# A change to a kernel

A Trainium2 kernel in raw Bass. Each change is traced through the code before it is run; then its result is given, and at the end why.

## The inputs

From the reference program:

~~~python
kernel_name = 'mk_perceiver_d4_seqx_r4_0a58b2'
~~~

The reference program's inputs, by name, type and shape:

~~~text
x: float32 [1, 128, 256]
ctx_768: float32 [1, 12544, 192]
mask_BxS2_bf1: bool [1, 12544]
L0_xattn_Wq: float32 [256, 256]
L0_xattn_Wk: float32 [192, 256]
L0_xattn_Wv: float32 [192, 256]
L0_xattn_Wo: float32 [256, 256]
L0_attn_W_qkv: float32 [768, 256]
L0_attn_b_qkv: float32 [768]
L0_attn_W_out: float32 [256, 256]
L0_attn_b_out: float32 [256]
L0_attn_W_gate: float32 [256, 256]
L0_attn_b_gate: float32 [256]
L0_attn_scale_gain: float32 [11, 16]
L0_attn_W_qscale: float32 [11, 16]
L0_attn_identity_bypass: float32 [16]
L0_ffn_gate_w: float32 [8, 256]
L0_ffn_w_gate: float32 [8, 1024, 256]
L0_ffn_w_up: float32 [8, 1024, 256]
L0_ffn_w_down: float32 [8, 256, 1024]
L1_xattn_Wq: float32 [256, 256]
L1_xattn_bq: float32 [256]
L1_xattn_Wk: float32 [192, 256]
L1_xattn_bk: float32 [256]
L1_xattn_Wv: float32 [192, 256]
L1_xattn_bv: float32 [256]
L1_xattn_Wo: float32 [256, 256]
L1_xattn_bo: float32 [256]
L1_attn_w_qkv: float32 [256, 768]
L1_attn_wo: float32 [256, 256]
L1_attn_lambda_q1: float32 [16]
L1_attn_lambda_q2: float32 [16]
L1_attn_lambda_k1: float32 [16]
L1_attn_lambda_k2: float32 [16]
L1_attn_norm_w: float32 [16, 16]
L1_ffn_router_w: float32 [8, 256]
L1_ffn_w1: float32 [8, 1024, 256]
L1_ffn_b1: float32 [8, 1024]
L1_ffn_w2: float32 [8, 256, 1024]
L1_ffn_b2: float32 [8, 256]
L2_xattn_Wq: float32 [256, 256]
L2_xattn_bq: float32 [256]
L2_xattn_Wk: float32 [192, 256]
L2_xattn_bk: float32 [256]
L2_xattn_Wv: float32 [192, 256]
L2_xattn_bv: float32 [256]
L2_xattn_Wo: float32 [256, 256]
L2_xattn_bo: float32 [256]
L2_attn_wq: float32 [256, 256]
L2_attn_wk: float32 [256, 256]
L2_attn_wv: float32 [256, 256]
L2_attn_wo: float32 [256, 256]
L2_ffn_Ws: float32 [256, 8]
L2_ffn_bs: float32 [8]
L2_ffn_W1: float32 [8, 256, 1024]
L2_ffn_b1: float32 [8, 1024]
L2_ffn_W2: float32 [8, 1024, 256]
L2_ffn_b2: float32 [8, 256]
L3_xattn_Wq: float32 [256, 1024]
L3_xattn_Wk: float32 [192, 1024]
L3_xattn_Wv: float32 [192, 1024]
L3_xattn_Wo: float32 [1024, 256]
L3_xattn_bo: float32 [256]
L3_xattn_q_down: float32 [256, 32]
L3_xattn_q_up: float32 [32, 1024]
L3_xattn_q_alpha: float32 [1]
L3_xattn_k_down: float32 [192, 32]
L3_xattn_k_up: float32 [32, 1024]
L3_xattn_k_alpha: float32 [1]
L3_xattn_v_down: float32 [192, 32]
L3_xattn_v_up: float32 [32, 1024]
L3_xattn_v_alpha: float32 [1]
L3_xattn_o_down: float32 [1024, 32]
L3_xattn_o_up: float32 [32, 256]
L3_xattn_o_alpha: float32 [1]
L3_xattn_Wk_ipa: float32 [192, 1024]
L3_xattn_Wv_ipa: float32 [192, 1024]
L3_attn_w_q: float32 [16, 64, 256]
L3_attn_w_k: float32 [16, 64, 256]
L3_attn_w_v: float32 [16, 64, 256]
L3_attn_w_o: float32 [1024, 256]
L3_ffn_Wg: float32 [256, 8]
L3_ffn_W1: float32 [8, 256, 1024]
L3_ffn_b1: float32 [8, 1024]
L3_ffn_W2: float32 [8, 1024, 256]
L3_ffn_b2: float32 [8, 256]
L3_ffn_Ws1: float32 [256, 1024]
L3_ffn_bs1: float32 [1024]
L3_ffn_Ws2: float32 [1024, 256]
L3_ffn_bs2: float32 [256]
~~~

## The kernel

This version passes the check below. Parts that the changes do not touch are left out, as marked.

~~~python
from contextlib import ExitStack
import numpy as np
import concourse.bass as bass
from concourse import mybir
F32 = mybir.dt.float32
BF16 = mybir.dt.bfloat16
F32R = mybir.dt.float32r
U8 = mybir.dt.uint8
U32 = mybir.dt.uint32
I32 = mybir.dt.int32
ALU = mybir.AluOpType
ACT = mybir.ActivationFunctionType
AX = mybir.AxisListType
T = 128
D = 256
DG = D // 128
H = 16
HD = D // H
C = 192
C1 = C - 128
NK = 12544
CH = 1792
NCH = NK // CH
TPC = CH // 128
SUB = CH // 4
GT = TPC // 2
GW = GT * 128
VW = HD + 1
SEG = 6 * HD
BIG = 3.3e38
CLAMP = 10000.0
BANK = 512
class Stage:
    def __init__(self, nc, ctx, tag):
        self.nc, self.ctx, self.tag, self.sems = nc, ctx, tag, {}
    def sem(self, name):
        if name not in self.sems:
            self.sems[name] = self.nc.alloc_semaphore(f"{self.tag}_{name}")
        return self.sems[name]
    def sb(self, name, shape, dt=F32):
        return self.ctx.enter_context(self.nc.sbuf_tensor(f"{self.tag}_{name}", shape, dt))
# ... lines 42 to 47 stand in the diff
class Shared:
    pass
def at_least(eng, sem, value):
    if isinstance(value, int) and value <= 0:
        return
    eng.wait_ge(sem, value)
def chain(eng, sem):
    count = [0]
    def link(ins):
        count[0] += 1
        ins.then_inc(sem, 1)
        eng.wait_ge(sem, count[0])
    return link
def dram(ap, offset, pattern):
    return bass.AP(ap.tensor, offset, pattern)
def bank(g, n, lo=0, hi=BANK):
    return g.ps[:, n * BANK + lo:n * BANK + hi]
def row_view(ap, offset, n, parts=128):
# ... lines 66 to 83 left out
def setup(nc, g, a):
    with ExitStack() as ctx:
        st = Stage(nc, ctx, "setup")
# ... lines 87 to 100 left out
        def _(dve):
            dve.memset(g.ones[:], 1.0)
            dve.memset(g.ones_bf[:], 1.0)
            dve.wait_ge(st.sem("band"), 1)
            dve.tensor_copy(g.ident_bf[:], g.ident)
            dve.tensor_copy(g.sel[:], g.ident[:, 0:32]).then_inc(st.sem("sel"), 1)
            dve.wait_ge(st.sem("sel"), 1)
            for i in range(1, 4):
# ... lines 109 to 124 stand in the diff
        low_a = [st.sb(f"low_a{i}", [128, W], F32R) for i in range(2)]
        both_b = [st.sb(f"both_b{i}", [128, W], F32R) for i in range(2)]
        w_a, w_b = st.sb("w_a", [128, 2, ND]), st.sb("w_b", [128, 2, ND])
        wh_a, wl_a = st.sb("wh_a", [128, 2, ND], F32R), st.sb("wl_a", [128, 2, ND], F32R)
        wh_b, wl_b = st.sb("wh_b", [128, 2, ND], F32R), st.sb("wl_b", [128, 2, ND], F32R)
        bk = st.sb("bk", [128, NL, DG])
        parts = [st.sb(f"parts{i}", [128, 3, W], BF16) for i in range(RING)]
        rest = [st.sb(f"rest{i}", [128, W]) for i in range(2)]
# ... lines 133 to 138 stand in the diff
            at = (4 + n % 2 * 2) * BANK
            return g.ps[:, at:at + 2 * BANK].rearrange("p (s c) -> p s c", s=2)[:, :, 0:ND // 2]
        block = st.block()
        @block.sync
        def _(sp):
            def load(i):
                keys = slice(i * W, i * W + W)
                if i >= 2:
                    sp.wait_ge(sem("split"), 2 * (i - 1))
                sp.dma_start(raw_a[i % 2][:], a["ctxT"][0:128, keys]).then_inc(sem(f"ctx{i % 2}"), 16)
                for copy in range(2):
                    sp.dma_start(raw_b[i % 2][copy * C1:copy * C1 + C1, :], a["ctxT"][128:C, keys])\
# ... lines 151 to 191 stand in the diff
                u = i * NK2 + n
                at_least(pe, sem("rest"), u - 1)
                out, p, cols = key_bank(u), i % 2, slice(n * 128, n * 128 + 128)
                for j, (w, x) in enumerate(((wh_a, high_a), (wh_a, low_a), (wl_a, high_a), (wh_b, both_b), (wl_b, both_b))):
                    for s in range(2):
                        last = pe.matmul(out[:, s, :], w[:, 0, cols], x[p][:, s * (W // 2):(s + 1) * (W // 2)],
                                         start=(j == 0), stop=(j == 4))
                last.then_inc(sem("key_in_psum"), 1)
            def value_tile(i, t):
                u = i * GT + t
                at_least(pe, sem("values"), u - 1)
                out, p, keys = value_bank(u), i % 2, slice(t * 128, t * 128 + 128)
                for j, (x, w) in enumerate(((high_a, wh_a), (high_a, wl_a), (low_a, wh_a), (both_b, wh_b), (both_b, wl_b))):
                    for s in range(2):
# ... lines 206 to 225 stand in the diff
                act.wait_ge(sem("rest"), u + 1)
                act.copy(parts[u % RING][:, 1, :], rest[u % 2][:]).then_inc(sem("middle"), 1)
            def round_context(i):
                act.wait_ge(sem(f"ctx{i % 2}"), 48 * (i // 2 + 1))
                at_least(act, sem("key_in_psum"), NK2 * (i - 1))
                at_least(act, sem("value_in_psum"), GT * (i - 1))
                act.activation(high_a[i % 2][:], raw_a[i % 2][:], ACT.Identity, accum_out=sums[:, 0, i:i + 1])\
# ... lines 233 to 242 stand in the diff
                for n in range(NK2):
                    u = i * NK2 + n
                    high(u)
                    if u > 0:
                        middle(u - 1)
                if i + 2 < NH:
                    round_context(i + 2)
# ... lines 250 to 255 stand in the diff
            def low_context(i):
                p = i % 2
                dve.wait_ge(sem("rounded"), 2 * i + 2)
# ... lines 259 to 269 stand in the diff
            def key_rest(i, n):
                u = i * NK2 + n
                l, k = n // DG, n % DG
                dve.wait_ge(sem("high"), u + 1)
                at_least(dve, sem("low"), u - 1)
                dve.scalar_tensor_tensor(out=rest[u % 2][:].rearrange("p (s c) -> p s c", s=2), in0=key_bank(u),
                                         scalar=bk[:, l, k:k + 1],
                                         in1=parts[u % RING][:, 0, :].rearrange("p (s c) -> p s c", s=2),
                                         op0=ALU.add, op1=ALU.subtract).then_inc(sem("rest"), 1)
# ... lines 279 to 296 stand in the diff
            for u in range(NH * NK2):
                pool.wait_ge(sem("middle"), u + 1)
                p = parts[u % RING]
                pool.tensor_tensor(p[:, 2, :], rest[u % 2][:], p[:, 1, :], ALU.subtract).then_inc(sem("low"), 1)
# ... lines 301 to 303 left out
def streamed_cross_attention(layer):
    masked, biased = layer == 0, layer > 0
    FLOOR = -1e20 if masked else -3.4e38
    P1 = SEG + 4 if masked else SEG
    P2 = SEG + 4 if masked else SEG + 3
    name = f"L{layer}_xattn"
    STACK = 16 * (7 if masked else 6)
    WIN = CH // 2
    DEEP = 3
    RING = DEEP * NCH
# ... lines 314 to 316 left out
    NG = NU * TPC // GROUP
    HELD = 4 * TPC
    PAIRS = [(c, min(2, NCH - c)) for c in range(0, NCH, 2)]
    def stage(nc, g, a):
# ... lines 321 to 326 stand in the diff
            qparts = st.sb("qparts", [128, 3, DG, T], BF16)
            q_stack = st.sb("q_stack", [128, H, T], BF16)
            keys = st.sb("keys", [128, RING, CH], BF16)
            values = st.sb("values", [128, RING, TPC, VW])
            probs = st.sb("probs", [128, HELD * 128])
            tops = st.sb("tops", [T, 2, 2 * NCH + 1])
            maxrest = st.sb("maxrest", [T, 1])
            maxparts = [st.sb(f"maxparts{i}", [T, 32], BF16) for i in range(2)]
# ... lines 335 to 344 stand in the diff
                return g.ps[:, at:at + 2 * BANK].rearrange("p (s c) -> p s c", s=2)[:, :, 0:WIN // 2]
            def score_bank(k):
                return bank(g, 4 + k % 3)
            def group_probs(k):
                at = k * GROUP % HELD * 128
                return probs[:, at:at + GROUP * 128]
            sum_bank = bank(g, 7, 0, T)
            gathered = bank(g, 2, 0, H * VW)
            @block.sync
            def _(sp):
                def fill(h, j):
                    c, n = PAIRS[j]
                    slot, landed = h % DEEP * NCH + c, sem(f"fill{h % DEEP}{j}")
                    for part, at, copies in ((0, 0, 3), (1, 3, 2), (2, 5, 1)):
                        src = dram(g.key_parts, ((layer * 3 + part) * D + h * HD) * NK + c * CH,
# ... lines 360 to 367 stand in the diff
                if biased:
                    for k in range(DG):
# ... lines 370 to 386 stand in the diff
                sp.wait_ge(sem("qparts"), 1)
                for part in range(3):
                    sp.dma_start(dram(g.query_parts, part * D * T, [[T, 128], [128 * T, DG], [1, T]]),
                                 qparts[:, part, :, :]).then_inc(sem("qparts_out"), 16)
                sp.wait_ge(sem("qparts_out"), 48)
                for at, copies in ((0, 3), (3, 2), (5, 1)):
                    for part in range(copies):
                        src = dram(g.query_parts, part * D * T, [[T, HD], [HD * T, H], [1, T]])
                        sp.dma_start(q_stack[at * HD + part:(at + copies) * HD:copies, :, :], src)\
                          .then_inc(sem("stack"), 16)
                if masked:
# ... lines 398 to 407 left out
            def _(pe):
                norm_tensor(pe, g, st)
                pe.wait_ge(sem("wq"), 16 * (3 if biased else 1))
                pe.wait_ge(sem("xnT"), 1)
                for k in range(DG):
                    for j in range(DG):
# ... lines 414 to 423 stand in the diff
                def top(v, w):
                    h, c, n = v // NCH, v % NCH, 2 * v + w
                    if w == 0 and c % 2 == 0:
                        pe.wait_ge(sem(f"fill{h % DEEP}{c // 2}"), 64 * (h // DEEP + 1))
                    at_least(pe, sem("maxed"), n - 1)
                    for s in range(2):
                        key = w * WIN + s * (WIN // 2)
                        last = pe.matmul(top_slot(n)[:, s, :], q_stack[0:P1, h, :],
                                         keys[0:P1, v % RING, key:key + WIN // 2], start=True, stop=True)
                    last.then_inc(sem("top"), 1)
                def scores(k):
                    h = (k * GROUP + GROUP - 1) // (NCH * TPC)
                    pe.wait_ge(sem("shifted"), 4 * (h + 1))
                    at_least(pe, sem("probs"), k - 2)
                    for i in range(GROUP):
                        tile = k * GROUP + i
                        u, key = tile // TPC, tile % TPC * 128
# ... lines 441 to 443 left out
                def sums(u):
# ... lines 445 to 449 left out
                    pe.wait_ge(sem("probs"), -(-(u + 1) * TPC // GROUP))
# ... lines 451 to 482 left out
            def _(act):
                def exp(k):
                    act.wait_ge(sem("scores"), k + 1)
                    at_least(act, sem("sums"), -(-(k * GROUP + GROUP - HELD) // TPC))
                    act.activation(group_probs(k), score_bank(k), ACT.Exp).then_inc(sem("probs"), 1)
                def copy_tiles(h):
                    act.wait_ge(sem("sums"), NCH * (h + 1))
                    act.copy(tiles[:, h, :], sum_bank).then_inc(sem("tiles"), 1)
# ... lines 491 to 501 left out
            def _(pool):
                link = chain(pool, sem("pool_step"))
# ... lines 504 to 510 left out
                def split(h):
                    pool.wait_ge(sem("negmax"), h + 1)
                    at_least(pool, sem("turned"), h - 1)
                    m, n, parts = neg_all[:, h:h + 1], 3 * h, maxparts[h % 2]
                    plain_copy(pool, g, parts[:, 0:1], m).then_inc(sem("split"), 1)
                    pool.wait_ge(sem("split"), n + 1)
                    pool.tensor_tensor(maxrest[:], m, parts[:, 0:1], ALU.subtract).then_inc(sem("split"), 1)
                    pool.wait_ge(sem("split"), n + 2)
                    plain_copy(pool, g, parts[:, 1:2], maxrest[:]).then_inc(sem("split"), 1)
                    pool.wait_ge(sem("split"), n + 3)
                    pool.tensor_tensor(parts[:, 2:3], maxrest[:], parts[:, 1:2], ALU.subtract)\
# ... lines 522 to 529 left out
                for h in range(H):
                    split(h)
                    place(h)
            @block.vector
            def _(dve):
                link = chain(dve, sem("dve_step"))
# ... lines 536 to 555 stand in the diff
                link(dve.tensor_copy(qparts[:, 1], qrest[:, 0]))
                dve.tensor_tensor(qparts[:, 2], qrest[:, 0], qparts[:, 1], ALU.subtract).then_inc(sem("qparts"), 1)
                link(dve.memset(tops[:], FLOOR))
                dve.memset(sum_bank, 0.0).then_inc(sem("sums_zero"), 1)
                def reduce_top(v, w):
                    h, c, n = v // NCH, v % NCH, 2 * v + w
                    dve.wait_ge(sem("top"), n + 1)
                    dve.tensor_reduce(tops[:, h % 2, 2 * c + w:2 * c + w + 1], top_slot(n), AX.XY, ALU.max)\
                       .then_inc(sem("maxed"), 1)
                def head_max(h):
                    dve.wait_ge(sem("maxed"), 2 * NCH * (h + 1))
                    dve.tensor_reduce(neg_all[:, h:h + 1], tops[:, h % 2, :], AX.X, ALU.max, negate=True)\
# ... lines 568 to 583 left out
def stacked_cross_attention(layer, clamped=False):
    masked, biased = layer == 0, layer > 0
# ... lines 586 to 592 left out
    def stage(nc, g, a):
        with ExitStack() as ctx:
# ... lines 595 to 602 left out
            keys = st.sb("keys", [128, H, CH], BF16)
            values = st.sb("values", [128, H, TPC, VW])
            probs = [st.sb(f"probs{i}", [128, GW]) for i in range(2)]
# ... lines 606 to 616 left out
            if clamped:
                max_rows = st.sb("max_rows", [4, T], BF16)
                low = st.sb("low", [128, T])
            if masked:
                mask8, maskf = st.sb("mask8", [128, NK // 128], U8), st.sb("maskf", [128, NK // 128])
                some, any_key = st.sb("some", [128, 1]), st.sb("any_key", [128, 1])
                drop, drop_bf = st.sb("drop", [128, NK // 128]), st.sb("drop_bf", [128, NK // 128], BF16)
            block = st.block()
            LAST = NCH * H - 1
# ... lines 626 to 631 left out
            def _(sp):
                def fill(c, h):
                    for part, at, copies in ((0, 0, 3), (1, 3, 2), (2, 5, 1)):
                        src = dram(g.key_parts, ((layer * 3 + part) * D + h * HD) * NK + c * CH,
                                   [[NK, HD], [0, copies], [1, CH]])
                        sp.dma_start(keys[at * HD:(at + copies) * HD, h, :], src).then_inc(sem(f"head{h}"), 16)
# ... lines 638 to 645 stand in the diff
                if biased:
                    for k in range(DG):
                        sp.dma_start(bq[:, k:k + 1], dram(a[f"{name}_bq"], 128 * k, [[1, 128], [1, 1]]))\
                          .then_inc(sem("wq"), 16)
                if masked:
                    sp.dma_start(mask8[:], a["mask"].rearrange("(p n) -> p n", p=128)).then_inc(sem("mask"), 16)
                    sp.wait_ge(sem("drop"), 1)
                    sp.dma_start(dram(g.mask_row, 0, [[NK // 128, 128], [1, NK // 128]]), drop_bf[:])\
                      .then_inc(sem("mask"), 16)
                    sp.wait_ge(sem("mask"), 32)
                sp.dma_start(keys[SEG:SEG + 3, :, :].rearrange("p h (n t) -> p (h n) t", t=128),
                             g.ones_bf[0:3, :].unsqueeze(1).to_broadcast([3, H * TPC, 128]))\
# ... lines 658 to 665 left out
                for at, copies in ((0, 3), (3, 2), (5, 1)):
                    for part in range(copies):
                        src = dram(g.query_parts, part * D * T, [[T, HD], [HD * T, H], [1, T]])
# ... lines 669 to 684 left out
            def _(pe):
# ... lines 686 to 693 left out
                if masked:
                    pe.wait_ge(sem("some"), 1)
                    pe.matmul(bank(g, 2, 0, 1), g.ones[:], some[:], start=True, stop=True)\
                      .then_inc(sem("mask_count"), 1)
# ... lines 698 to 706 left out
                def turn_max(u, h):
                    pe.wait_ge(sem("maxparts"), u + 1)
                    at_least(pe, sem("part_out"), u - 2)
                    if clamped:
                        at_least(pe, sem("low"), u)
# ... lines 712 to 716 left out
                def scores(u, h, gr):
                    if gr == 0:
                        pe.wait_ge(sem("shifted"), u + 1)
                    at_least(pe, sem("probs"), 2 * (u - 1) + gr + 1)
                    for t in range(GT):
                        key = (gr * GT + t) * 128
# ... lines 723 to 726 left out
                def sums(u, h, gr):
                    pe.wait_ge(sem("probs"), 2 * u + gr + 1)
# ... lines 729 to 742 left out
                def chunk(c, first=False, last=False):
                    for h in range(H):
# ... lines 745 to 759 left out
                        if not (first and h == 0):
                            pe.wait_ge(sem("shifted"), u + 1 if last and h == H - 1 else u + 2)
                            if clamped and not (last and h == H - 1):
                                pe.wait_ge(sem("low"), u + 2)
# ... lines 764 to 778 left out
            def _(act):
                def exp(u, gr):
                    act.wait_ge(sem("clamped" if clamped else "scores"), 2 * u + gr + 1)
                    at_least(act, sem("sums"), 2 * (u - 1) + gr + 1)
                    act.activation(probs[gr][:], score_banks(gr), ACT.Exp).then_inc(sem("probs"), 1)
                def copy_tiles(u):
                    act.wait_ge(sem("sums"), 2 * (u + 1))
                    at_least(act, sem("gathered"), u)
                    act.copy(tiles[:], bank(g, 6, 0, T)).then_inc(sem("tiles"), 1)
# ... lines 788 to 790 left out
                def chunk(c, first=False, last=False):
                    for h in range(H):
                        u = c * H + h
                        if clamped and not (last and h == H - 1):
                            act.wait_ge(sem("max_turned"), u + 2)
                            at_least(act, sem("low_in_psum"), u + 1)
                            act.copy(max_rows[:], small_bf).then_inc(sem("max_rows"), 1)
# ... lines 798 to 804 left out
                if clamped:
                    act.wait_ge(sem("max_turned"), 1)
                    act.copy(max_rows[:], small_bf).then_inc(sem("max_rows"), 1)
# ... lines 808 to 814 left out
            def _(pool):
                link = chain(pool, sem("pool_step"))
# ... lines 817 to 826 left out
                def split(u, h):
# ... lines 828 to 831 left out
                    parts = maxparts[h % 2]
                    plain_copy(pool, g, parts[:, 0:1], m).then_inc(sem("split"), 1)
                    pool.wait_ge(sem("split"), n + 1)
                    pool.tensor_tensor(maxrest[:], m, parts[:, 0:1], ALU.subtract).then_inc(sem("split"), 1)
                    pool.wait_ge(sem("split"), n + 2)
                    plain_copy(pool, g, parts[:, 1:2], maxrest[:]).then_inc(sem("split"), 1)
                    pool.wait_ge(sem("split"), n + 3)
# ... lines 839 to 873 left out
            def _(dve):
                link = chain(dve, sem("dve_step"))
# ... lines 876 to 881 left out
                if masked:
                    dve.wait_ge(sem("mask"), 16)
                    link(dve.tensor_copy(maskf[:], mask8[:]))
                    dve.tensor_reduce(some[:], maskf[:], AX.X, ALU.add).then_inc(sem("some"), 1)
                    dve.wait_ge(sem("mask_count"), 1)
                    link(dve.tensor_scalar(any_key[:], bank(g, 2, 0, 1), 0.5, None, ALU.is_gt))
                    link(dve.tensor_scalar(drop[:], maskf[:], -1.0, BIG, ALU.add, ALU.mult))
                    dve.tensor_scalar(drop_bf[:], drop[:], any_key[:], None, ALU.mult).then_inc(sem("drop"), 1)
# ... lines 890 to 921 left out
                           .then_inc(sem("low"), 1)
                def clamp(u, gr):
                    dve.wait_ge(sem("scores"), 2 * u + gr + 1)
                    dve.wait_ge(sem("low"), u + 1)
# ... lines 926 to 1000 left out
                link = chain(dve, sem("dve_step"))
# ... lines 1002 to 1050 left out
        st = Stage(nc, ctx, "clip_guard")
        sem = st.sem
# ... lines 1053 to 1057 left out
            link = chain(dve, sem("dve_step"))
# ... lines 1059 to 1080 left out
TW = 2 * C + 2
def wide_buffers(nc, g, ctx):
    def sb(name, shape, dt=F32):
        return ctx.enter_context(nc.sbuf_tensor(f"wide_{name}", shape, dt))
# ... lines 1085 to 1092 left out
def load_chunk(sp, g, a, c, sem):
    keys = slice(c * CH, c * CH + CH)
    sp.dma_start(g.ctx_a[:], a["ctxT"][0:128, keys]).then_inc(sem, 16)
    for copy in range(2):
        sp.dma_start(g.ctx_b[copy * C1:copy * C1 + C1, :], a["ctxT"][128:C, keys]).then_inc(sem, 16)
    src = dram(a["ctx"], c * CH * C, [[C, 128], [128 * C, TPC], [1, C]])
    sp.dma_start(g.tok[:], src).then_inc(sem, 16)
def split_context(pool, g, slot, sem, at):
# ... lines 1101 to 1106 left out
    low = g.both_b[C1:, slot, :]
    pool.tensor_tensor(low, g.ctx_b[C1:, :], low, ALU.subtract).then_inc(sem, 1)
    pool.wait_ge(sem, at + 4)
def split_tokens(pool, g, slot, sem, at):
    high, low = g.tokens[:, slot, :, 0:C], g.tokens[:, slot, :, C + 2:TW]
# ... lines 1112 to 1115 left out
def absorbed_queries(nc, g, a):
    n = "L3_xattn_"
    with ExitStack() as ctx:
        st = Stage(nc, ctx, "L3_q")
        sem = st.sem
# ... lines 1121 to 1137 left out
        def _(sp):
            def load(dst, src):
                sp.dma_start(dst, src).then_inc(sem("loads"), 16)
# ... lines 1141 to 1160 left out
        def _(pe):
# ... lines 1162 to 1173 left out
            for j in range(2):
                cols = slice(j * BANK, j * BANK + BANK)
# ... lines 1176 to 1180 left out
            for i in range(IG):
                cols = slice(i * 128, i * 128 + 128)
# ... lines 1183 to 1188 left out
            for i in range(IG):
                cols = slice(i * 128, i * 128 + 128)
# ... lines 1191 to 1195 left out
            for j in range(2):
                cols = slice(j * BANK, j * BANK + BANK)
# ... lines 1198 to 1248 left out
            split_context(pool, g, 0, sem("split"), 0)
            split_tokens(pool, g, 0, sem("split"), 4)
        @block.vector
        def _(dve):
            link = chain(dve, sem("dve_step"))
# ... lines 1254 to 1265 left out
            for j in range(2):
                cols = slice(j * BANK, j * BANK + BANK)
# ... lines 1268 to 1307 left out
def absorbed_cross_attention(nc, g, a):
    with ExitStack() as ctx:
        st = Stage(nc, ctx, "L3_units")
        sem = st.sem
        raw = [st.sb(f"raw{i}", [T, CH]) for i in range(2)]
        high = [st.sb(f"high{i}", [128, GW], F32R) for i in range(2)]
        low = [st.sb(f"low{i}", [128, GW], F32R) for i in range(2)]
# ... lines 1315 to 1325 left out
                    sp.wait_ge(sem("split"), 6 * (c - 1))
# ... lines 1327 to 1332 left out
                    pe.wait_ge(sem("split"), 6 * c)
# ... lines 1334 to 1342 left out
                pe.wait_ge(sem("probs"), 2 * u + gr + 1)
                at_least(pe, sem("low"), 2 * (u - 1) + gr + 1)
# ... lines 1345 to 1350 left out
                pe.wait_ge(sem("low"), 2 * u + gr + 1)
# ... lines 1352 to 1379 left out
                    act.activation(half, half, ACT.Exp, bias=new).then_inc(sem("probs"), 1)
# ... lines 1381 to 1402 left out
                split_context(pool, g, p, sem("split"), n)
                if c >= 2:
                    pool.wait_ge(sem("sums"), 2 * H * (c - 1))
                split_tokens(pool, g, p, sem("split"), n + 4)
# ... lines 1407 to 1422 left out
                at_least(dve, sem("probs"), 2 * (u - 3))
# ... lines 1424 to 1431 left out
                dve.tensor_tensor(low[gr][:], turned_banks(gr), high[gr][:], ALU.subtract).then_inc(sem("low"), 1)
# ... lines 1433 to 1461 left out
        st = Stage(nc, ctx, "L3_out")
        sem = st.sem
# ... lines 1464 to 1525 left out
            link = chain(dve, sem("dve_step"))
# ... lines 1527 to 1549 left out
    def __init__(self, st, n, width, lhsT, rhs, value, mask=None):
        self.st, self.n, self.nb, self.width = st, n, n // 4, width
        self.lhsT, self.rhs, self.value, self.mask = lhsT, rhs, value, mask
        self.p = st.sb("weights", [T, n, T])
# ... lines 1554 to 1559 left out
        sem, nb = self.st.sem, self.nb
# ... lines 1561 to 1584 left out
        sem = self.st.sem
# ... lines 1586 to 1607 left out
        sem, nb = self.st.sem, self.nb
# ... lines 1609 to 1627 left out
    sem = st.sem
# ... lines 1629 to 1637 left out
    sem = st.sem
# ... lines 1639 to 1646 left out
        st = Stage(nc, ctx, "L1_attn")
        sem = st.sem
# ... lines 1649 to 1668 left out
              .then_inc(sem("late"), 16)
# ... lines 1670 to 1687 left out
            pe.wait_ge(sem("late"), 32)
# ... lines 1689 to 1711 left out
            link = chain(dve, sem("dve_step"))
# ... lines 1713 to 1738 left out
            dve.wait_ge(sem("late"), 32)
# ... lines 1740 to 1749 left out
        st = Stage(nc, ctx, "L2_attn")
        sem = st.sem
# ... lines 1752 to 1790 left out
            pe.wait_ge(sem("late"), 16)
# ... lines 1792 to 1804 left out
            link = chain(dve, sem("dve_step"))
# ... lines 1806 to 1837 left out
        st = Stage(nc, ctx, "L3_attn")
        sem = st.sem
# ... lines 1840 to 1880 left out
            pe.wait_ge(sem("late"), 16)
# ... lines 1882 to 1904 left out
            link = chain(dve, sem("dve_step"))
# ... lines 1906 to 1939 left out
        st = Stage(nc, ctx, "L0_attn")
        sem = st.sem
# ... lines 1942 to 2019 left out
            link = chain(dve, sem("dve_step"))
# ... lines 2021 to 2082 left out
            dve.wait_ge(sem("late"), 32)
            link(dve.tensor_tensor(g.x[:], g.x[:], bo[:], ALU.add))
            add_projected(dve, g, st, attnT, 0)
E = 8
FF = 1024
FG = FF // 128
# ... lines 2089 to 2091 left out
def expert_ffn(layer, router, w1, w2, w_up=None, router_bias=None, b1=None, b2=None, shared=None, picks=None,
               eps=None, gelu=False):
    n = f"L{layer}_ffn_"
    NE = E + (shared is not None)
    NU = 2 * NE
    LEAD = 1 if w_up else 2
    def stage(nc, g, a):
        with ExitStack() as ctx:
# ... lines 2100 to 2102 left out
            probs, weights = st.sb("probs", [T, E]), st.sb("weights", [T, NE])
# ... lines 2104 to 2133 left out
            def _(sp):
                def load(e, par, name1, name2, nameup=None, at=None):
                    at = e if at is None else at
                    at_least(sp, sem("inner_in_psum"), 2 * e - 2)
                    for buf, name in ((w1_buf, name1), (up_buf, nameup)):
                        if name:
                            src = dram(a[n + name], at * (D * FF), [[FF, 128], [128 * FF, DG], [1, FF]])
                            sp.dma_start(buf[par][:], src).then_inc(sem(f"w1_{par}"), 16)
                    at_least(sp, sem("back"), 2 * e - 2)
                    src = dram(a[n + name2], at * (D * FF), [[D, 128], [128 * D, FG], [1, D]])
                    sp.dma_start(w2_buf[par][:], src).then_inc(sem(f"w2_{par}"), 16)
# ... lines 2145 to 2164 left out
            def _(pe):
# ... lines 2166 to 2206 left out
                if picks:
                    pe.wait_ge(sem("probs"), 1)
                    pe.transpose(bank(g, 7, 0, T)[0:E, :], probs[:], g.ident).then_inc(sem("probsT_in_psum"), 1)
                    pe.wait_ge(sem("weightsT"), 1)
                    pe.transpose(bank(g, 7, 0, E), weightsT[:], g.ident[0:E, 0:E]).then_inc(sem("weights_in_psum"), 1)
                else:
                    pe.wait_ge(sem("weights"), 1)
                    pe.transpose(bank(g, 7, 0, T)[0:NE, :], weights[:], g.ident).then_inc(sem("weightsT_in_psum"), 1)
# ... lines 2215 to 2227 left out
            def _(act):
                act.wait_ge(sem("logits_shifted"), 1)
                act.activation(probs[:], probs[:], ACT.Exp).then_inc(sem("logits_exp"), 1)
# ... lines 2231 to 2261 left out
            def _(dve):
                link = chain(dve, sem("dve_step"))
# ... lines 2264 to 2274 left out
                dve.tensor_scalar(probs[:], probs[:], top[:], None, ALU.subtract).then_inc(sem("logits_shifted"), 1)
# ... lines 2276 to 2279 left out
                if picks:
                    last.then_inc(sem("probs"), 1)
# ... lines 2282 to 2292 left out
                else:
# ... lines 2294 to 2297 left out
                    other = probs[:].unsqueeze(1).to_broadcast(wide)
# ... lines 2299 to 2311 left out
                    dve.tensor_scalar(weights[:, 0:E], taken[:], total[:], None, ALU.mult).then_inc(sem("weights"), 1)
# ... lines 2313 to 2366 left out
def build(nc, a, out, stages=None):
    with ExitStack() as ctx:
        g = Shared()
        def sb(name, shape, dt=F32):
            return ctx.enter_context(nc.sbuf_tensor(name, shape, dt))
# ... lines 2372 to 2375 left out
        g.band, g.zeros = sb("band", [128, 255]), sb("zeros", [T, H])
        g.ident = g.band[:, 127:255]
        g.ident_bf = sb("ident_bf", [128, 128], BF16)
# ... lines 2379 to 2388 stand in the diff
        run = {name for name in ORDER} if stages is None else set(stages)
        setup(nc, g, a)
        for name, stage in ORDER.items():
# ... lines 2392 to 2394 left out
def store(nc, g, out):
    with ExitStack() as ctx:
        st = Stage(nc, ctx, "store")
# ... lines 2398 to 2432 left out
def kernel(**inputs):
# ... lines 2434 to 2437 left out
    for name, array in layout(inputs).items():
        arrays[f"in_{name}"] = array
        args[name] = nc.dram_tensor(f"in_{name}", array.shape, mybir.dt.from_np(array.dtype),
                                    kind="ExternalInput").ap()
# ... lines 2442 to 2444 left out
~~~

## The check

Each version is built for the chip and then run in the instruction-level simulator with its race detector on. The run must end, and the outputs must be finite and agree with the reference within bounds. A version can fail by a data race, a semaphore race, a deadlock, NaN or inf, wrong values, a read of memory that it has not written, or a refusal by the build. The simulator fills memory that was never written with NaN and refuses most reads of bytes that still belong to an earlier tile. The race detector takes semaphore waits and drains, with what follows from them, as order. Queue order serves between TensorE's matmuls and transposes, except in the row-tile case below; on another engine it does not order a compute instruction's write after an earlier compute instruction's read, whatever the distance. It also counts as data races, when nothing orders them, two engines on one PSUM bank and 32-partition quadrant, reads included; two matmuls from different row tiles of one tiling mode into one bank and quadrant; and two Pool instructions in which different Q7 cores both read or both write the same 16 partitions, the cores being counted from each operand's start partition. A wait on an engine's compute instruction covers its earlier compute instructions. Most reads of SBUF or PSUM bytes last written under another tensor's name are refused, padding included.

## Change 1, to the kernel above

~~~diff
--- before.py
+++ after.py
@@ -42,6 +42,8 @@
     def block(self):
         self.ctx.callback(self.clear)
         return self.ctx.enter_context(self.nc.Block())
+    def adopt(self, other):
+        self.sems.update({f"{other.tag}_{name}": sem for name, sem in other.sems.items()})
     def clear(self):
         self.nc.clear_and_free_semaphores(list(self.sems.values()))
         self.nc.all_engine_barrier()
@@ -109,16 +111,20 @@
                 dve.tensor_tensor(g.sel[:], g.sel[:], g.ident[:, 32 * i:32 * i + 32], ALU.add)\
                    .then_inc(st.sem("sel"), 1)
                 dve.wait_ge(st.sem("sel"), i + 1)
+PARTS_RING = 6
 def project_context(nc, g, a):
     NL = 3
     W = CH // 2
     NH = 2 * NCH
     NK2 = NL * DG
     ND = NL * D
-    RING = 6
+    RING = PARTS_RING
     with ExitStack() as ctx:
         st = Stage(nc, ctx, "proj")
-        sem = st.sem
+        sem, written = st.sem, g.drain.sem
+        mask8, maskf = st.sb("mask8", [128, NK // 128], U8), st.sb("maskf", [128, NK // 128])
+        some = st.sb("some", [128, 1])
+        drop, drop_bf = st.sb("drop", [128, NK // 128]), st.sb("drop_bf", [128, NK // 128], BF16)
         raw_a = [st.sb(f"raw_a{i}", [128, W]) for i in range(2)]
         raw_b = [st.sb(f"raw_b{i}", [128, W]) for i in range(2)]
         high_a = [st.sb(f"high_a{i}", [128, W], F32R) for i in range(2)]
@@ -133,6 +139,13 @@
         values = [st.sb(f"values{i}", [128, NL * H, TPC, VW]) for i in range(2)]
         sums = st.sb("sums", [128, 2, NH])
         LOADS = 16 * (6 * NL + 4)
+        late = [("value", i, t) for i in (NH - 2, NH - 1) for t in range(GT)]
+        LAST = []
+        for i in (NH - 2, NH - 1):
+            for n in range(NK2):
+                LAST.append(("key", i, n))
+                LAST.extend(late[:2])
+                del late[:2]
         def key_bank(n):
             return g.ps[:, (n % 2) * 2 * BANK:(n % 2 + 1) * 2 * BANK].rearrange("p (s c) -> p s c", s=2)[:, :, 0:W // 2]
         def value_bank(n):
@@ -151,41 +164,40 @@
                       .then_inc(sem(f"ctx{i % 2}"), 16)
             def store_values(c, l):
                 sp.wait_ge(sem("values"), TPC * (c + 1))
-                dst = dram(g.values, l * g.layer_values + c * 128 * TPC * VW,
-                           [[TPC * VW, 128], [NCH * 128 * TPC * VW, H], [1, TPC * VW]])
-                src = values[c % 2][:, l * H:l * H + H, :, :].rearrange("p h t e -> p h (t e)")
-                sp.dma_start(dst, src).then_inc(sem(f"values_out{c % 2}"), 16)
+                dst = dram(g.values, l * g.layer_values + c * 128 * H * TPC * VW,
+                           [[H * TPC * VW, 128], [1, H * TPC * VW]])
+                src = values[c % 2][:, l * H:l * H + H, :, :].rearrange("p h t e -> p (h t e)")
+                sp.dma_start(dst, src).then_inc(written(f"values_out{c % 2}"), 16)
+            def store_parts(u):
+                i, n = u // NK2, u % NK2
+                l, k = n // DG, n % DG
+                sp.wait_ge(sem("low"), u + 1)
+                dst = dram(g.key_parts, ((l * 3) * D + k * 128) * NK + i * W, [[NK, 128], [D * NK, 3], [1, W]])
+                sp.dma_start(dst, parts[u % RING][:]).then_inc(written(f"parts_out{u % RING}"), 16)
+            load(0)
             for l in range(NL):
                 cols = slice(l * D, l * D + D)
                 for w, name in ((0, "Wk"), (1, "Wv")):
-                    src = a[f"L{l}_xattn_{name}"]
-                    sp.dma_start(w_a[:, w, cols], src[0:128, :]).then_inc(sem("weights"), 16)
-                    for copy in range(2):
-                        sp.dma_start(w_b[copy * C1:copy * C1 + C1, w, cols], src[128:C, :]).then_inc(sem("weights"), 16)
-                if l > 0:
-                    for k in range(DG):
-                        sp.dma_start(bk[:, l, k:k + 1], dram(a[f"L{l}_xattn_bk"], 128 * k, [[1, 128], [1, 1]]))\
-                          .then_inc(sem("weights"), 16)
-            load(0)
+                    sp.dma_start(w_a[:, w, cols], a[f"L{l}_xattn_{name}"][0:128, :]).then_inc(sem("weights"), 16)
             load(1)
-            for i in range(NH):
+            sp.wait_ge(sem("drop"), 1)
+            sp.dma_start(dram(g.mask_row, 0, [[NK // 128, 128], [1, NK // 128]]), drop_bf[:])\
+              .then_inc(written("mask_out"), 16)
+            for i in range(NH - 2):
                 for n in range(NK2):
-                    l, k, u = n // DG, n % DG, i * NK2 + n
-                    sp.wait_ge(sem("low"), u + 1)
-                    dst = dram(g.key_parts, ((l * 3) * D + k * 128) * NK + i * W, [[NK, 128], [D * NK, 3], [1, W]])
-                    sp.dma_start(dst, parts[u % RING][:]).then_inc(sem(f"parts_out{u % RING}"), 16)
+                    store_parts(i * NK2 + n)
                     if n == 0 and i + 2 < NH:
                         load(i + 2)
                     if i >= 2 and n == 3 + i % 2:
                         store_values(i // 2 - 1, i % 2)
                     if i >= 2 and i % 2 == 1 and n == 1:
                         store_values(i // 2 - 1, 2)
-            for l in range(NL):
-                store_values(NCH - 1, l)
-            for r in range(RING):
-                sp.wait_ge(sem(f"parts_out{r}"), 16 * len(range(r, NH * NK2, RING)))
-            for r in range(2):
-                sp.wait_ge(sem(f"values_out{r}"), 16 * NL * len(range(r, NCH, 2)))
+            for n in range(2 * NK2):
+                store_parts((NH - 2) * NK2 + n)
+                if n in (0, 2, 4):
+                    store_values(NCH - 2, n // 2)
+                if n in (7, 8, 9):
+                    store_values(NCH - 1, n - 7)
         @block.tensor
         def _(pe):
             def key_tile(i, n):
@@ -206,20 +218,26 @@
                         last = pe.matmul(out[:, s, :], x[p][:, keys], w[:, 1, s * (ND // 2):(s + 1) * (ND // 2)],
                                          start=(j == 0), stop=(j == 4))
                 last.then_inc(sem("value_in_psum"), 1)
+            pe.wait_ge(sem("some"), 1)
+            pe.matmul(bank(g, 7, 0, 1), g.ones[:], some[:], start=True, stop=True).then_inc(sem("mask_count"), 1)
             pe.wait_ge(sem("weight_parts"), 4)
-            for i in range(NH):
+            pe.wait_ge(sem("drop"), 1)
+            for i in range(NH - 2):
                 pe.wait_ge(sem("split"), 2 * (i + 1))
                 for n in range(NK2):
                     key_tile(i, n)
                     value_tile(i, n)
                 value_tile(i, GT - 1)
                 pe.wait_ge(sem("value_in_psum"), GT * (i + 1))
+            pe.wait_ge(sem("split"), 2 * NH)
+            for kind, i, n in LAST:
+                (key_tile if kind == "key" else value_tile)(i, n)
         @block.scalar
         def _(act):
             def high(u):
                 l, k = u % NK2 // DG, u % DG
                 act.wait_ge(sem("key_in_psum"), u + 1)
-                at_least(act, sem(f"parts_out{u % RING}"), 16 * (u // RING))
+                at_least(act, written(f"parts_out{u % RING}"), 16 * (u // RING))
                 act.activation(parts[u % RING][:, 0, :].rearrange("p (s c) -> p s c", s=2), key_bank(u), ACT.Identity,
                                bias=bk[:, l, k:k + 1]).then_inc(sem("high"), 1)
             def middle(u):
@@ -233,10 +251,21 @@
                    .then_inc(sem("rounded"), 1)
                 act.activation(both_b[i % 2][:], raw_b[i % 2][:], ACT.Identity, accum_out=sums[:, 1, i:i + 1])\
                    .then_inc(sem("rounded"), 1)
+            act.dma_start(mask8[:], a["mask"].rearrange("(p n) -> p n", p=128)).then_inc(sem("mask"), 16)
+            for l in range(NL):
+                cols = slice(l * D, l * D + D)
+                for w, name in ((0, "Wk"), (1, "Wv")):
+                    for copy in range(2):
+                        act.dma_start(w_b[copy * C1:copy * C1 + C1, w, cols], a[f"L{l}_xattn_{name}"][128:C, :])\
+                           .then_inc(sem("weights"), 16)
+                if l > 0:
+                    for k in range(DG):
+                        act.dma_start(bk[:, l, k:k + 1], dram(a[f"L{l}_xattn_bk"], 128 * k, [[1, 128], [1, 1]]))\
+                           .then_inc(sem("weights"), 16)
+            round_context(0)
             act.wait_ge(sem("weights"), LOADS)
             act.copy(wh_a[:], w_a[:]).then_inc(sem("weights_rounded"), 1)
             act.copy(wh_b[:], w_b[:]).then_inc(sem("weights_rounded"), 1)
-            round_context(0)
             round_context(1)
             act.wait_ge(sem("bk_zero"), 1)
             for i in range(NH):
@@ -250,6 +279,7 @@
             middle(NH * NK2 - 1)
         @block.vector
         def _(dve):
+            link = chain(dve, sem("dve_step"))
             dve.memset(bk[:, 0, :], 0.0).then_inc(sem("bk_zero"), 1)
             for i in range(2):
                 dve.memset(values[i][:, :, :, HD:VW], 1.0).then_inc(sem("ones"), 1)
@@ -259,11 +289,18 @@
                 dve.tensor_tensor(low_a[p][:], raw_a[p][:], high_a[p][:], ALU.subtract).then_inc(sem("split"), 1)
                 dve.tensor_tensor(both_b[p][C1:, :], raw_b[p][C1:, :], both_b[p][C1:, :], ALU.subtract)\
                    .then_inc(sem("split"), 1)
+            dve.wait_ge(sem("mask"), 16)
+            link(dve.tensor_copy(maskf[:], mask8[:]))
+            dve.tensor_reduce(some[:], maskf[:], AX.X, ALU.add).then_inc(sem("some"), 1)
+            dve.wait_ge(sem("mask_count"), 1)
+            link(dve.tensor_scalar(g.any_key[:], bank(g, 7, 0, 1), 0.5, None, ALU.is_gt))
+            link(dve.tensor_scalar(drop[:], maskf[:], -1.0, BIG, ALU.add, ALU.mult))
+            dve.tensor_scalar(drop_bf[:], drop[:], g.any_key[:], None, ALU.mult).then_inc(sem("drop"), 1)
+            low_context(0)
             dve.wait_ge(sem("weights_rounded"), 1)
             dve.tensor_tensor(wl_a[:], w_a[:], wh_a[:], ALU.subtract).then_inc(sem("weight_parts"), 2)
             dve.wait_ge(sem("weights_rounded"), 2)
             dve.tensor_tensor(wl_b[:], w_b[:], wh_b[:], ALU.subtract).then_inc(sem("weight_parts"), 2)
-            low_context(0)
             low_context(1)
             dve.wait_ge(sem("bk_zero"), 1)
             dve.wait_ge(sem("ones"), 2)
@@ -279,18 +316,19 @@
             def take_value(i, t):
                 c = i // 2
                 if i % 2 == 0 and t == 0:
-                    at_least(dve, sem(f"values_out{c % 2}"), 16 * NL * (c // 2))
+                    at_least(dve, written(f"values_out{c % 2}"), 16 * NL * (c // 2))
                 dve.wait_ge(sem("value_in_psum"), i * GT + t + 1)
                 out = values[c % 2][:, :, i % 2 * GT + t, 0:HD].rearrange("p (s n) d -> p s n d", s=2)
                 dve.tensor_copy(out, value_bank(i * GT + t).rearrange("p s (n d) -> p s n d", d=HD))\
                    .then_inc(sem("values"), 1)
-            for i in range(NH):
+            for i in range(NH - 2):
                 for n in range(NK2):
                     key_rest(i, n)
                     take_value(i, n)
                 take_value(i, GT - 1)
-                if i + 2 < NH:
-                    low_context(i + 2)
+                low_context(i + 2)
+            for kind, i, n in LAST:
+                (key_rest if kind == "key" else take_value)(i, n)
             dve.tensor_reduce(g.ctx_sum[:], sums[:], AX.X, ALU.add)
         @block.gpsimd
         def _(pool):
@@ -321,6 +359,8 @@
         with ExitStack() as ctx:
             st = Stage(nc, ctx, name)
             sem = st.sem
+            if masked:
+                st.adopt(g.drain)
             wq, bq = st.sb("wq", [128, DG, D]), st.sb("bq", [128, DG])
             q = st.sb("q", [128, DG, T])
             qrest = st.sb("qrest", [128, 2, DG, T])
@@ -335,10 +375,6 @@
             max_rows = [st.sb(f"max_rows{i}", [T, 32], BF16) for i in range(2)]
             tiles = st.sb("tiles", [128, H, T])
             neg_all, acc = g.neg_all, g.acc
-            if masked:
-                mask8, maskf = st.sb("mask8", [128, NK // 128], U8), st.sb("maskf", [128, NK // 128])
-                some, any_key = st.sb("some", [128, 1]), st.sb("any_key", [128, 1])
-                drop, drop_bf = st.sb("drop", [128, NK // 128]), st.sb("drop_bf", [128, NK // 128], BF16)
             block = st.block()
             def top_slot(n):
                 at = n % 2 * 2 * BANK
@@ -360,8 +396,8 @@
                                    [[NK, HD], [0, copies], [1, n * CH]])
                         dst = keys[at * HD:(at + copies) * HD, slot:slot + n, :].rearrange("p n k -> p (n k)")
                         sp.dma_start(dst, src).then_inc(landed, 16)
-                    src = dram(g.values, layer * g.layer_values + (h * NCH + c) * 128 * TPC * VW,
-                               [[TPC * VW, 128], [128 * TPC * VW, n], [1, TPC * VW]])
+                    src = dram(g.values, layer * g.layer_values + (c * 128 * H + h) * TPC * VW,
+                               [[H * TPC * VW, 128], [128 * H * TPC * VW, n], [1, TPC * VW]])
                     sp.dma_start(values[:, slot:slot + n, :, :].rearrange("p n t e -> p n (t e)"), src)\
                       .then_inc(landed, 16)
                 sp.dma_start(wq[:], a[f"{name}_Wq"].rearrange("(k p) n -> p k n", p=128)).then_inc(sem("wq"), 16)
@@ -370,17 +406,17 @@
                         sp.dma_start(bq[:, k:k + 1], dram(a[f"{name}_bq"], 128 * k, [[1, 128], [1, 1]]))\
                           .then_inc(sem("wq"), 16)
                 if masked:
-                    sp.dma_start(mask8[:], a["mask"].rearrange("(p n) -> p n", p=128)).then_inc(sem("mask"), 16)
+                    for r in range(PARTS_RING):
+                        sp.wait_ge(g.drain.sem(f"parts_out{r}"), 16 * 2 * NCH)
+                    for r in range(2):
+                        sp.wait_ge(g.drain.sem(f"values_out{r}"), 16 * 3 * len(range(r, NCH, 2)))
+                    sp.wait_ge(g.drain.sem("mask_out"), 16)
                 sp.dma_start(keys[SEG:SEG + 3, :, :].rearrange("p s (n t) -> p (s n) t", t=128),
                              g.ones_bf[0:3, :].unsqueeze(1).to_broadcast([3, RING * TPC, 128]))\
                   .then_inc(sem("key_rows"), 16)
                 for j in range(len(PAIRS)):
                     fill(0, j)
                 if masked:
-                    sp.wait_ge(sem("drop"), 1)
-                    sp.dma_start(dram(g.mask_row, 0, [[NK // 128, 128], [1, NK // 128]]), drop_bf[:])\
-                      .then_inc(sem("mask"), 16)
-                    sp.wait_ge(sem("mask"), 32)
                     for p in range(DEEP):
                         sp.dma_start(keys[SEG + 3:SEG + 4, p * NCH:p * NCH + NCH, :],
                                      dram(g.mask_row, 0, [[NK, 1], [CH, NCH], [1, CH]])).then_inc(sem("key_rows"), 16)
@@ -414,10 +450,6 @@
                         last = pe.matmul(bank(g, k, 0, T), wq[:, j, k * 128:k * 128 + 128], g.xnT[:, j, :],
                                          start=(j == 0), stop=(j == DG - 1))
                 last.then_inc(sem("q_in_psum"), 1)
-                if masked:
-                    pe.wait_ge(sem("some"), 1)
-                    pe.matmul(bank(g, 2, 0, 1), g.ones[:], some[:], start=True, stop=True)\
-                      .then_inc(sem("mask_count"), 1)
                 pe.wait_ge(sem("stack"), STACK)
                 pe.wait_ge(sem("key_rows"), 16 * (1 + DEEP) if masked else 16)
                 pe.wait_ge(sem("q"), 1)
@@ -536,20 +568,12 @@
                 norm_vector(dve, g, st, link)
                 if not biased:
                     link(dve.memset(bq[:], 0.0))
-                if masked:
-                    dve.wait_ge(sem("mask"), 16)
-                    link(dve.tensor_copy(maskf[:], mask8[:]))
-                    dve.tensor_reduce(some[:], maskf[:], AX.X, ALU.add).then_inc(sem("some"), 1)
-                    dve.wait_ge(sem("mask_count"), 1)
-                    link(dve.tensor_scalar(any_key[:], bank(g, 2, 0, 1), 0.5, None, ALU.is_gt))
-                    link(dve.tensor_scalar(drop[:], maskf[:], -1.0, BIG, ALU.add, ALU.mult))
-                    dve.tensor_scalar(drop_bf[:], drop[:], any_key[:], None, ALU.mult).then_inc(sem("drop"), 1)
                 dve.wait_ge(sem("q_in_psum"), 1)
                 for k in range(DG):
                     link(dve.tensor_scalar(q[:, k, :], bank(g, k, 0, T), bq[:, k:k + 1], HD ** -0.5,
                                            ALU.add, ALU.mult))
                 if masked:
-                    link(dve.tensor_scalar(q[:], q[:], any_key[:], None, ALU.mult))
+                    link(dve.tensor_scalar(q[:], q[:], g.any_key[:], None, ALU.mult))
                 dve.tensor_copy(qparts[:, 0], q[:]).then_inc(sem("q"), 1)
                 dve.wait_ge(sem("q"), 1)
                 link(dve.tensor_tensor(qrest[:, 0], q[:], qparts[:, 0], ALU.subtract))
@@ -638,8 +662,8 @@
                     if masked:
                         sp.dma_start(keys[SEG + 3:SEG + 4, h, :], dram(g.mask_row, c * CH, [[CH, 1], [1, CH]]))\
                           .then_inc(sem(f"head{h}"), 16)
-                    src = dram(g.values, layer * g.layer_values + h * NCH * 128 * TPC * VW + c * 128 * TPC * VW,
-                               [[TPC * VW, 128], [1, TPC * VW]])
+                    src = dram(g.values, layer * g.layer_values + (c * (128 * H) + h) * (TPC * VW),
+                               [[H * TPC * VW, 128], [1, TPC * VW]])
                     sp.dma_start(values[:, h, :, :].rearrange("p t e -> p (t e)"), src)\
                       .then_inc(sem(f"head{h}"), 16)
                 sp.dma_start(wq[:], a[f"{name}_Wq"].rearrange("(k p) n -> p k n", p=128)).then_inc(sem("wq"), 16)
@@ -2379,10 +2403,12 @@
         g.sel = sb("sel", [128, 32])
         g.ones, g.ones_bf = sb("ones", [128, 128]), sb("ones_bf", [128, 128], BF16)
         g.clip = sb("clip", [1, 1], I32)
+        g.any_key = sb("any_key", [128, 1])
+        g.drain = Stage(nc, ctx, "written")
         g.ctx_sum = sb("ctx_sum", [128, 2])
         g.key_parts = nc.dram_tensor("key_parts", (3, 3, D, NK), BF16, kind="Internal").ap()
         g.layer_values = H * NCH * 128 * TPC * VW
-        g.values = nc.dram_tensor("values_scratch", (3, H, NCH, 128, TPC * VW), F32, kind="Internal").ap()
+        g.values = nc.dram_tensor("values_scratch", (3, NCH, 128, H, TPC * VW), F32, kind="Internal").ap()
         g.query_parts = nc.dram_tensor("query_parts", (3, D, T), BF16, kind="Internal").ap()
         g.mask_row = nc.dram_tensor("mask_row", (1, NK), BF16, kind="Internal").ap()
         g.acc, g.neg_all = sb("acc", [T, H, VW]), sb("neg_all", [T, H])
~~~

### Trace

1. The hunks in order.
 - `adopt` copies another stage's semaphores into `self.sems`, so that `clear` frees them.
 - `project_context` gains `PARTS_RING`, `written = g.drain.sem` and five mask tensors ahead of `raw_a`.
 - `late`/`LAST` interleave the last two half chunks' keys and values.
 - SP: the value layout becomes (c, p, h, t e); stores signal `written(...)`; the weight loads are split; a mask_row store is added; the final waits are removed.
 - PE: a mask matmul in bank 7 and the LAST loop.
 - ACT: loads of mask, w_b and bk; `round_context(0)` moves earlier.
 - DVE: the mask arithmetic, an earlier `low_context(0)`, the LAST loop.
 - L0_xattn: adopts the semaphores, loses its mask code, and SP waits on the `written` counts before `key_rows`.
 - Both readers of g.values get new offsets; `g.any_key` and `g.drain` are globals.

2. Do the weight counts still meet? `LOADS` = 16*(6*3+4) = 352. SP issues 6 w_a loads; ACT issues 12 w_b and 4 bk loads. That makes 22 loads, 352. ACT's loads precede its own `act.wait_ge(sem("weights"), LOADS)`, so nothing waits on itself.

3. Mask startup: can it cycle? ACT loads mask8; DVE waits mask 16 and makes `some`; PE waits `some` and writes bank 7; DVE waits mask_count, then writes any_key, drop and drop_bf; SP and PE wait on drop. `load(0)`, the w_a loads and `load(1)` come before SP's wait and need nothing from it, and the chain needs nothing from SP. No cycle.

4. Bank 7: value_bank(1) covers banks 6 and 7. DVE's read of `bank(g, 7, 0, 1)` precedes the `drop` increment on DVE, and `pe.wait_ge(sem("drop"), 1)` stands before any tile, so that line orders the reuse. The operands are legal: PE takes SBUF fp32, and DVE takes one PSUM input. any_key is linked before drop_bf reads it, and drop is linked too.

5. LAST: with NH = 14, NK2 = 6 and GT = 7, `late` holds 14 values, two placed after each key, so all are out after seven keys. PE and DVE walk the same list, and ACT's `high`/`middle` follow the key order.
 - First trip: PE waits split 28. DVE has run `low_context(i + 2)` for i = 0..11, giving contexts 0..13: 28.
 - `round_context(13)` runs in ACT's i = 11 and needs 72 keys and 84 values, which PE's first loop produces.
 - key_tile u needs rest u-1, and value_tile u needs values u-1, both from earlier items of the list.
 The order holds on a middle trip and on the last alike.

6. Values ring: take_value(12, 0) has c = 6 and waits values_out0 at 16*3*3 = 144. Chunks 0, 2, 4 go there, and chunk 4 is stored at i = 10 and 11. Chunk 5 goes at n = 0, 2, 4 of the tail, with values 84 already reached. Chunk 6 goes at n = 7..9 with values 98, taken after the seventh key of LAST. SP stalled at n = 7 has already stored parts 0..7, so ACT's six-slot ring does not block those keys. No deadlock.

7. Totals in L0: 84 part tiles over 6 slots is 14 each, and `16 * 2 * NCH` = 224. Values need 16*3*4 = 192 and 16*3*3 = 144. All match. adopt runs after project_context has made the semaphores if ORDER puts proj first; ORDER is only partly printed.

8. The DRAM layout: the writer offset is c*128*H*TPC*VW with partition step H*TPC*VW and h inside. The reader uses (c*128*H + h)*TPC*VW with the same step and chunk step 128*H*TPC*VW. The stacked reader agrees, so values are not permuted.

9. Removed waits: proj's end no longer waits for parts_out and values_out, and mask_out has no wait there either. The stores read the SBUF tensors `parts`, `values[...]` and `drop_bf`, which the ExitStack frees. What covers their bytes in the next stage? The exit has only semaphore clearing and `all_engine_barrier`. The Trainium skill's DMA page states that a DMA's landing is known only from its full completion count, and that one queue does not order two DMAs. A barrier of engines is not that count.

10. Offsets from the common base, in bytes per partition.
 - proj: the mask tensors end at 98+392+4+392+196 = 1082, with drop_bf the last 196. raw, high, low and both add 35840 (36922); w_a and w_b 12288 (49210); rounded weights 24576 (73786); bk 24 (73810); parts 32256 (106066); rest 7168 (113234); values 91392 (204626); sums 112 (204738).
 - L0_xattn: wq 0..2048; with bq, q, qrest, qparts and q_stack 10760; keys 75264 (86024); values 19992 (106016); probs 28672 (134688); then tops.
 Padding moves these by less than 200 bytes.

11. Does the total fit? Printed globals add 1020+64+256+128+512+256+4+4+8+1088+64 = 3404, giving 208142 against about 208 KiB. The globals in left-out lines cannot be added, so the sum stays open; x and xnT at 1024 each would still fit. Such a size also means that the next stage must reuse proj's bytes.

12. Does L0 write reused bytes before SP's drain waits? `sp.dma_start(wq[:], ...)` is issued above those waits. It covers 0..2048, which contains drop_bf at about 886..1082, read by the mask_row DMA. `mask_out` is waited only afterwards. The store is old by then, but no wait orders it.

13. A second place: `link(dve.memset(tops[:], FLOOR))` writes near 134688..134808, inside values[0] at 113234..158930. The chunk 6 stores, among SP's last, read values[0]. DVE reaches the memset through q_in_psum, which needs wq, xnT and the norm, none behind values_out0. The SP waits gate the keys fill and PE's `top`, not this memset. Nothing printed orders the two.

14. Does the drain cover keys, values and probs? The fills follow the SP waits, and probs follow scores behind the fills, so those close. Only the early small tensors escape.

15. Weighing: counts, layout and the interleave hold. The reuse of SBUF under in-flight stores, at wq over drop_bf and at tops over values[0], lacks an order on every schedule, given stack-like allocation and a block exit that does not wait for DMAs. Both of those are unseen. A data race in SBUF at the start of the first cross-attention is the forecast.

Verdict before the run: it fails with a data race (chance of passing: 27 in 100).

### Result

The version read memory that it had not written, or went out of bounds.

~~~text
RuntimeError: Attempt to read data for sbuf tensor proj_values0 (id: 55) accessed memory that's potentially conflicting with
  - L0_xattn_maxparts0 (line 41, 
~~~

## Trying a fix

Step 13 found it: proj_values0, read by the last stores, lies under early small tensors of L0_xattn. The message names maxparts0, just above that step's tops and likely filled in a left-out Pool line; it is cut after line 41. Step 12's drop_bf slip is mended too.

~~~diff
--- before.py
+++ after.py
@@ -128,4 +128,6 @@
         raw_a = [st.sb(f"raw_a{i}", [128, W]) for i in range(2)]
         raw_b = [st.sb(f"raw_b{i}", [128, W]) for i in range(2)]
+        parts = [st.sb(f"parts{i}", [128, 3, W], BF16) for i in range(RING)]
+        values = [st.sb(f"values{i}", [128, NL * H, TPC, VW]) for i in range(2)]
         high_a = [st.sb(f"high_a{i}", [128, W], F32R) for i in range(2)]
         low_a = [st.sb(f"low_a{i}", [128, W], F32R) for i in range(2)]
@@ -135,7 +137,5 @@
         wh_b, wl_b = st.sb("wh_b", [128, 2, ND], F32R), st.sb("wl_b", [128, 2, ND], F32R)
         bk = st.sb("bk", [128, NL, DG])
-        parts = [st.sb(f"parts{i}", [128, 3, W], BF16) for i in range(RING)]
         rest = [st.sb(f"rest{i}", [128, W]) for i in range(2)]
-        values = [st.sb(f"values{i}", [128, NL * H, TPC, VW]) for i in range(2)]
         sums = st.sb("sums", [128, 2, NH])
         LOADS = 16 * (6 * NL + 4)
@@ -199,4 +199,5 @@
                 if n in (7, 8, 9):
                     store_values(NCH - 1, n - 7)
+            sp.wait_ge(written("mask_out"), 16)
         @block.tensor
         def _(pe):
@@ -367,11 +368,11 @@
             qparts = st.sb("qparts", [128, 3, DG, T], BF16)
             q_stack = st.sb("q_stack", [128, H, T], BF16)
-            keys = st.sb("keys", [128, RING, CH], BF16)
-            values = st.sb("values", [128, RING, TPC, VW])
-            probs = st.sb("probs", [128, HELD * 128])
             tops = st.sb("tops", [T, 2, 2 * NCH + 1])
             maxrest = st.sb("maxrest", [T, 1])
             maxparts = [st.sb(f"maxparts{i}", [T, 32], BF16) for i in range(2)]
             max_rows = [st.sb(f"max_rows{i}", [T, 32], BF16) for i in range(2)]
+            keys = st.sb("keys", [128, RING, CH], BF16)
+            values = st.sb("values", [128, RING, TPC, VW])
+            probs = st.sb("probs", [128, HELD * 128])
             tiles = st.sb("tiles", [128, H, T])
             neg_all, acc = g.neg_all, g.acc
~~~

The stored parts and values now span about 15418 to 139066. In L0_xattn, keys, values, probs and tiles span about 11140 to 143260, and all of them are written only behind SP's full counts. Early small tensors sit below and any norm scratch likely above. The mask_out wait frees drop_bf. Totals stay the same, and about 4 KB of slack on either side absorbs padding. The remaining risk is a left-out early write to tiles, or another stage between the two. Chance of passing: 80 in 100.

The patched version passed the check.

The run bears out that nothing in `L0_xattn` overwrites a store's source before the store has read it any more; it does not say which hunk did it, nor was it run on a chip. The patch cures the fault and keeps the stores draining into the next stage. Its `written("mask_out")` wait is more order than needed: "Step 12's drop_bf slip" was no fault, as shown below. The Pool writer is a guess at left-out lines.

## Why change 1 failed

The rule comes from the check: most reads of SBUF or PSUM bytes last written under another tensor's name are refused. Before change 1, proj's closing waits on `values_out0` and `values_out1` kept the sources allocated until their stores had landed.

ACT's last ring wait in proj, `16 * 13` on slot 5, reaches only the tail's n = 5, so it leaves out the chunk 6 stores. With the closing waits gone, such a store could still be reading `values[0]` when `L0_xattn` wrote `maxparts0` over its bytes. The printed writes of `maxparts0`, in `split`, come behind SP's full counts through `negmax`, so the early write must stand on a left-out line.

On a chip (not run), the store could put overwritten values in DRAM.

The trace in hindsight. Step 13 reached the right buffer and stores, with `link(dve.memset(tops[:], FLOOR))` as the writer; `maxparts0` begins 124 bytes further on, padding aside. Step 15 then chose a data race. The check's sentence on bytes "last written under another tensor's name" already gave this refusal its own class, and the trace never weighed it.

Step 12 is false in "no wait orders it". The mask_row store and the later `store_parts` both have 128 as their slowest dimension on each side, so by the Trainium skill's DMA page both use all 16 DMA engines. ACT's `written(f"parts_out{u % RING}")` waits on later stores of the same SP queue. A strongly ordered increment lands after that engine's earlier writes, so the mask_row store is over before proj ends. The patched version waits for `mask_out` as well, so its pass does not test this.

By the same kind of reasoning step 13's "Nothing printed orders the two" is false for `tops`. The `wq` load follows the chunk 6 stores on the SP queue and both use all 16 engines. Within one ring a later write comes after an earlier read, and DVE's memset of `tops` waits for that load through `q_in_psum`. Step 15 repeats both errors in "lacks an order on every schedule".

To carry over. When a stage's closing DMA waits move into the next stage, lay both stages' SBUF out from the common base and check every tensor written before those waits against the source of each store still outstanding. Count which stores earlier ring waits already cover. An overlap is a fault only where nothing orders the write after the store's read, be it a wait or a later load's place in the same rings.
